# A change to a kernel

A Trainium2 kernel in raw Bass. Each change is traced through the code before it is run; then its result is given, and at the end why.

## The inputs

From the reference program:

~~~python
kernel_name = 'mk_gnn_resnorm_d4_gnn_r8_03eb74'
~~~

The reference program's inputs, by name, type and shape:

~~~text
x: float32 [1250, 1024]
src: int32 [21250]
dst: int32 [21250]
edge_type_8: int32 [21250]
L0_gnn_W: float32 [1024, 1024]
L0_gnn_b: float32 [1024]
L1_gnn_W_self0: float32 [1024, 1024]
L1_gnn_W_neigh0: float32 [1024, 1024]
L1_gnn_b0: float32 [1024]
L1_gnn_W_self1: float32 [1024, 1024]
L1_gnn_W_neigh1: float32 [1024, 1024]
L1_gnn_b1: float32 [1024]
L2_gnn_rms_w: float32 [1024]
L2_gnn_W_down: float32 [1024, 256]
L2_gnn_Wl: float32 [256, 256]
L2_gnn_Wr: float32 [256, 256]
L2_gnn_att: float32 [4, 64]
L2_gnn_W_up: float32 [256, 1024]
L3_gnn_weight: float32 [8, 1024, 1024]
L3_gnn_root: float32 [1024, 1024]
L3_gnn_bias: float32 [1024]
L3_gnn_w_gate: float32 [2048, 1024]
L3_gnn_b_gate: float32 [1024]
~~~

## The kernel

This version passes the check below. Parts that the changes do not touch are left out, as marked.

~~~python
from contextlib import ExitStack
import concourse.bass as bass
from concourse import mybir
F32 = mybir.dt.float32
F32R = mybir.dt.float32r
F16 = mybir.dt.float16
I32 = mybir.dt.int32
ALU = mybir.AluOpType
ACT = mybir.ActivationFunctionType
AX = mybir.AxisListType
N = 1250
D = 1024
NT = 10
EP = 125
ET = 170
NREL = 8
ROWS = [128] * 9 + [98]
HW = [640, 610]
HC = [[(0, 384), (384, 256)], [(0, 384), (384, 226)]]
CH = [(0, 418), (418, 416), (834, 416)]
# ... lines 21 to 25 left out
XS = 1024.0
# ... lines 27 to 32 left out
class Queue:
# ... lines 34 to 36 left out
    def wait(self, tok):
        sem, v = tok
        if v > self.seen.get(sem, 0):
            self.seen[sem] = v
            self.items.append(lambda e: e.wait_ge(sem.h, v))
    def put(self, fn, deps, sem, k):
        last = {}
        for s, v in deps:
            last[s] = max(v, last.get(s, 0))
        for t in last.items():
            self.wait(t)
        if sem is None:
            self.items.append(fn)
            return None
        sem.n += k
        self.items.append(lambda e: fn(e).then_inc(sem.h, k))
        return (sem, sem.n)
# ... lines 54 to 60 stand in the diff
        def sem(name):
# ... lines 62 to 69 stand in the diff
        X1 = dram("X1", (N, D))
        X2 = dram("X2", (N, D))
# ... lines 72 to 77 stand in the diff
        P, V, A, G = sem("P"), sem("V"), sem("A"), sem("G")
        dmas = []
        def dsem(name):
            s = sem(name)
            dmas.append(s)
            return s
        def pe(fn, *deps):
            return PE.put(fn, deps, P, 1)
        def dv(fn, *deps, chain=True):
            if chain:
                DV.wait((V, V.n))
            return DV.put(fn, deps, V, 1)
        def ac(fn, *deps):
            return AC.put(fn, deps, A, 1)
        def pl(fn, *deps):
            return PL.put(fn, deps, G, 1)
        def dma(q, s, o, i, *deps, scattered=False):
            return q.put(lambda e: e.dma_start(o, i, allow_slow_non_contiguous=scattered), deps, s, 16)
        def barrier(also=()):
            for q in (PE, DV, AC, SP):
                for s in (P, V, A, *bar_dmas, *also):
                    q.wait((s, s.n))
        banks = [ctx.enter_context(nc.psum_tensor(f"ps{i}", [128, 512], F32)) for i in range(8)]
        free = [[] for _ in range(8)]
        turn = [0]
        def bank(n=8):
            b = turn[0] % n
            turn[0] += 1
            return b, banks[b]
        def mm(b, ap, pairs, *deps):
            for t in (*free[b], *deps):
                PE.wait(t)
            n = len(pairs)
            for q, (l, r) in enumerate(pairs):
                f = (lambda e, l=l, r=r, q=q: e.matmul(ap, l, r, start=(q == 0), stop=(q == n - 1)))
                tok = PE.put(f, (), P if q == n - 1 else None, 1)
            return tok
        ident = at("ident", [128, 128], F32, 0)
# ... lines 116 to 130 left out
        rw = at("rw", [128, 8], F32, 17.625)
        brel = at("brel", [128, 8], F32, 17.65625)
        bg = at("bg", [128, 8], F32, 17.6875)
# ... lines 134 to 139 left out
        mvb = at("mvb", [128, NT, 2], F32, 18.28125)
        rsd = at("rsd", [128, NT], F32, 18.375)
        vpe = at("vpe", [128, NT], F32, 18.4375)
        nmr = at("nmr", [128, NT], F32, 18.5)
        stb = at("stb", [128, NT, 4, 6], F32, 18.5625)
        O = 19.5
# ... lines 146 to 161 left out
        s_e = dsem("s_e")
        for n, a in enumerate((src, dst, ety)):
            t_e = dma(SP, s_e, ei[:, n, :], a.rearrange("(p t) -> p t", t=ET))
        s_z0 = [dsem(f"s_z0{i}") for i in range(3)]
# ... lines 166 to 168 left out
        s_w0 = dsem("s_w0")
        wt = at("wt", [128, 8, D], F32, O + 40)
# ... lines 171 to 173 left out
        s_bc = dsem("s_bc")
        t_b = dma(SP, s_bc, bc[:, :], b0.rearrange("(a n) -> a n", a=1).broadcast_to([128, D]))
        s_z1 = dsem("s_z1")
# ... lines 177 to 189 left out
        def dedupe(w, t0, n):
            for g in range(t0, t0 + n, 4):
                ts = list(range(g, min(g + 4, t0 + n)))
                b, ps = bank()
                for t in free[b]:
                    PE.wait(t)
# ... lines 196 to 228 left out
        s_t0 = [dsem(f"s_t0{i}") for i in range(3)]
# ... lines 230 to 234 left out
        bar_dmas = []
        yraw = at("yraw", [128, NT, D], F32, O)
        t_ones = dv(lambda e: e.memset(mvb[:, :, :], 1.0), chain=False)
        more = (None for q in range(5) for _ in dedupe(1, 34 * q, 34))
# ... lines 239 to 249 left out
        for _ in more:
# ... lines 251 to 253 left out
        s_sl = [dsem(f"s_sl{i}") for i in range(5)]
# ... lines 255 to 274 left out
        s_bd = dsem("s_bd")
        for k in range(NT):
            t_bd = dma(SP, s_bd, BD[128 * k:128 * k + ROWS[k], :], bp[0:ROWS[k], k, :].bitcast(F32), t_bp)
        pv = psd[:, 0:20].rearrange("p (i c) -> p i c", c=2)
        dv(lambda e: e.tensor_copy(deg[:, 0:9], pv[:, 0:9, 0]), t_d)
        free[bd] = [dv(lambda e: e.tensor_copy(deg[0:98, 9:10], pv[0:98, 9:10, 0]))]
        def rsqrt(y, v, t, deps=()):
# ... lines 282 to 287 left out
        def stats(i, j, v, deps):
            return dv(lambda e: e.bn_stats(stb[0:ROWS[i], i, j, :], v), *deps, chain=False)
        def aggregate(i, n):
            r = ROWS[i]
            return dv(lambda e: e.bn_aggr(mvb[0:r, i, :], stb[0:r, i, 0:n, :].rearrange("p a b -> p (a b)")))
        def rstd(i0, i1):
            dv(lambda e: e.tensor_scalar(out=vpe[:, i0:i1], in0=mvb[:, i0:i1, 1], scalar1=LN_EPS, scalar2=None, op0=ALU.add))
            rsqrt(rsd[:, i0:i1], vpe[:, i0:i1], nmr[:, i0:i1])
            return dv(lambda e: e.scalar_tensor_tensor(out=nmr[:, i0:i1], in0=mvb[:, i0:i1, 0], scalar=-1.0,
                                                       in1=rsd[:, i0:i1], op0=ALU.mult, op1=ALU.mult))
# ... lines 298 to 311 left out
        xT = at("xT", [128, 8, N], F32, O)
        xtl = at("xtl", [128, 8, N], F32R, O)
        xth = at("xth", [128, 8, N], F32R, O + 39.25)
        am = at("am", [128, NT, N], F32R, O + 78.5)
        zt = [at(f"zt{i}", [128, D], F32, kb) for i, kb in enumerate((3, 11.75, O + 128, O + 132))]
        s_xr = [dsem(f"s_xr{i}") for i in range(4)]
        s_xo = [dsem(f"s_xo{i}") for i in range(4)]
        def transpose_rows(i, tile, deps, split):
            r = ROWS[i]
            for h in range(2):
                b, ps = bank()
                for t in (*free[b], *deps):
                    PE.wait(t)
                for m in range(4):
                    k = 4 * h + m
                    f = (lambda e, k=k, m=m, ps=ps: e.transpose(
                        ps[:, 128 * m:128 * m + r], tile[0:r, 128 * k:128 * k + 128], ident[0:r, 0:r]))
                    tok = PE.put(f, (), P if m == 3 else None, 1)
                pv = ps[:, :].rearrange("p (m c) -> p m c", m=4)[:, :, 0:r]
                s = (slice(None), slice(4 * h, 4 * h + 4), slice(128 * i, 128 * i + r))
                if split:
                    t = ac(lambda e, pv=pv, s=s: e.activation(xth[s], pv, ACT.Copy), tok)
                    free[b] = [dv(lambda e, pv=pv, s=s: e.tensor_tensor(xtl[s], pv, xth[s].bitcast(F32), ALU.subtract),
                                  t, chain=False)]
                else:
                    free[b] = [ac(lambda e, pv=pv, s=s: e.activation(xT[s], pv, ACT.Copy), tok)]
            return tok
        def turn_counts(d):
            r = ROWS[d]
            for g in range(3):
                b, ps = bank()
                ks = list(range(4 * g, min(4 * g + 4, NT)))
                for t in free[b]:
                    PE.wait(t)
# ... lines 346 to 410 left out
        s_wp = [dsem(f"s_wp{i}") for i in range(2)]
        s_ho = [dsem(f"s_ho{i}") for i in range(5)]
        s_tx = [dsem(f"s_tx{i}") for i in range(5)]
        wp_used = [[t_bp_read[9], t_bd], [t_bp_read[9], t_bd]]
        wb_used = [[t_bp_read[5], t_bd], [t_bp_read[7], t_bd]]
# ... lines 416 to 432 left out
        def sage(ws, wn, t_n, ready, finish):
            t_xi = {0: ready(0)}
            for q in range(4):
                for i in range(NT):
# ... lines 437 to 441 left out
                    t1 = ac(lambda e, i=i, r=r, ps=ps: e.activation(hhi[0:r, i, :], ps[0:r, 0:256], ACT.Copy), tok)
# ... lines 443 to 465 left out
        for q in (DV, AC, SP):
            for t in (*stores, t_bd):
                q.wait(t)
        t_b = load_bias(bb0, t_x1)
        t_z1 = fill_counts(2)
        s_tr = dsem("s_tr")
# ... lines 472 to 474 left out
        s_em = dsem("s_em")
# ... lines 476 to 503 left out
        s_lt = [dsem(f"s_lt{i}") for i in range(NL)]
# ... lines 505 to 518 left out
        zl = [at(f"zl{i}", [128, D], F32, kb) for i, kb in enumerate(
            (11.75, O + 147.5, O + 151.5, O + 155.5, O + 159.5, O + 179.5, O + 183.5))]
        NZ = len(zl)
        s_zl = [dsem(f"s_zl{i}") for i in range(NZ)]
        s_x2 = [dsem(f"s_x2{i}") for i in range(NZ)]
        t_zl, t_x2, z_rows = {}, {}, {}
# ... lines 525 to 555 left out
        def norm_x2(i, t):
            r, a = ROWS[i], i % NZ
            t_x2[i] = ac(lambda e: e.activation(zl[a][0:r, :], zl[a][0:r, :], ACT.Identity, scale=rsd[0:r, i:i + 1],
                                                bias=nmr[0:r, i:i + 1]), t_rs[i], *t)
            t_st[i] = dma(AC, s_x2[a], X2[128 * i:128 * i + r, :], zl[a][0:r, :], t_x2[i])
# ... lines 561 to 573 stand in the diff
        dma(SP, s_wd, rw[:, :], rmsw.rearrange("(k p) -> p k", p=128), scattered=True)
        dma(SP, s_wd, wd[:, :, :], wdown.rearrange("(k p) n -> p k n", p=128), t_l1)
        dma(SP, s_wd, wlr[:, 0, :, :], wl.rearrange("(k p) n -> p k n", p=128))
        dma(SP, s_wd, wlr[:, 1, :, :], wr.rearrange("(k p) n -> p k n", p=128))
        t_wd = dma(SP, s_wd, atb[:, :],
                   att.rearrange("h d -> (h d)").rearrange("(a n) -> a n", a=1).broadcast_to([128, 256]), t_l1)
        dv(lambda e: e.tensor_tensor(t10[:, :], rsd[:, :], rsd[:, :], ALU.mult))
# ... lines 581 to 590 stand in the diff
                t = dma(SP, s_zl[a], zl[a][0:r, :], ZD[128 * n:128 * n + r, :], t_p, t_st[i], *z_rows[n])
# ... lines 592 to 602 stand in the diff
        t_kept = [t_st[i] for i in range(NT)]
        t_on = dv(lambda e: e.memset(xlx[:, :, :, 64:65], 1.0), t_p, *t_kept)
        s_xl = dsem("s_xl")
        for i in range(NT):
            r = ROWS[i]
# ... lines 608 to 614 left out
            t0 = dv(lambda e, i=i, r=r, ps=ps: e.tensor_scalar(
# ... lines 616 to 629 left out
        for i0, i1, r in ((0, 9, 128), (9, 10, 98)):
            t_ed = diag_logits(dv, zg, zh, ed, atb, xlx, xrn, i0, i1, r, t_wd)
        s_ed = dsem("s_ed")
        diag = EM.rearrange("a (b h) -> (a b) h", h=4)
        for i in range(NT):
# ... lines 635 to 644 stand in the diff
        used = [[], []]
        LAG = 8
        def put_logits(t):
            PL.put(lambda e: e.indirect_dma_start(
# ... lines 649 to 654 stand in the diff
                tok = PL.put(lambda e, buf=buf, tab=tab, row=row, a=a, m=m, t=t: e.indirect_dma_start(
                    out=buf[a][:, m, :], out_offset=None, in_=tab,
                    in_offset=bass.IndirectOffsetOnAxis(ap=ei[:, row, t:t + 1], axis=0)),
                    (t_xl, *used[a]), s_g[a], 16)
            if m == NB - 1:
                last = logits(gl[a][:, :, :], gr[a][:, :, :],
                              ee[:, t - NB + 1:t + 1, :].rearrange("p m h -> p (m h)"), NB,
                              gl[a][:, :, :], gr[a][:, :, :], tok)
# ... lines 663 to 674 stand in the diff
        NPT = 11
        pt = [at(f"pt{i}", [128, 4, 128], F32, O + 128 + 2 * i) for i in range(NPT)]
        gn = at("gn", [128, NT, 256], F32, O + 160.25)
        gT = at("gT", [128, 2, N], F32, O + 170.25)
        wu = at("wu", [128, 2, D], F32, O + 180.25)
        mx = at("mx", [128, 2, 4], F32, O + 69.5)
        rd = at("rd", [128, 2, 4], F32, O + 69.5625)
        s_eb = [dsem(f"s_eb{i}") for i in range(2)]
        t_wu = dma(SP, s_wd, wu[:, :, :], wup.rearrange("(k p) n -> p k n", p=128))
        t_exp, t_eb, eb_used, t_max = {}, {}, [[], []], {}
        pt_used = [[] for _ in range(NPT)]
        pb_used = [[] for _ in range(6)]
        pturn = [0]
        parts_of, t_sum, t_gn = {}, {}, {}
        def load_logits(i):
            r, a = ROWS[i], i % 2
            t_eb[i] = dma(SP, s_eb[a], eb[a][0:r, :, :], EM[128 * i:128 * i + r, :].rearrange("p (s h) -> p s h", h=4),
# ... lines 692 to 694 left out
        s_nb = [dsem(f"s_nb{i}") for i in range(2)]
# ... lines 696 to 710 left out
        def turn_over(i, h):
            r, s = ROWS[i], (4 * i + h) % 6
            parts_of[i, h] = []
            for g in range(3):
                ks = list(range(4 * g, min(4 * g + 4, NT)))
                b, ps = bank(6)
                for t in (*free[b], t_exp[i, h]):
                    PE.wait(t)
# ... lines 719 to 724 left out
                for kk, rk in ([(ks, 128)] if g < 2 else [(ks[0:1], 128), (ks[1:2], 98)]):
                    m0 = kk[0] - ks[0]
                    pv = ps[0:rk, :].rearrange("p (m c) -> p m c", m=4)[:, m0:m0 + len(kk), 0:r]
# ... lines 728 to 743 left out
        def normalise(i):
            r, a, b = ROWS[i], i % 2, 6 + i % 2
            pv = banks[b][0:r, 0:260].rearrange("p (h c) -> p h c", h=4)
# ... lines 747 to 753 left out
        def turn_back(i):
            r = ROWS[i]
            b, ps = bank(6)
            for t in (*free[b], t_gn[i]):
                PE.wait(t)
            for k in range(2):
                f = (lambda e, k=k: e.transpose(
                    ps[:, 128 * k:128 * k + r], gn[0:r, i, 128 * k:128 * k + 128], ident[0:r, 0:r]))
                tok = PE.put(f, (), P if k == 1 else None, 1)
            free[b] = [ac(lambda e: e.activation(
                gT[:, :, 128 * i:128 * i + r], ps[:, 0:256].rearrange("p (k c) -> p k c", k=2)[:, :, 0:r], ACT.Copy), tok)]
        load_logits(0)
        load_logits(1)
        for h in range(4):
            maxima(0, h)
        exponentials(0, 0)
        exponentials(0, 1)
        heads = [(i, h) for i in range(NT) for h in range(4)]
        for g, (i, h) in enumerate(heads):
            turn_over(i, h)
            if g + 2 < len(heads):
# ... lines 775 to 792 left out
        s_2l = dsem("s_2l")
        t_2l = [dma(SP, s_2l, z3[i][0:ROWS[i], :], X2[128 * i:128 * i + ROWS[i], :], *eb_used[0],
                    *(eb_used[1] if i > 3 else ())) for i in range(NT)][-1]
        bar_dmas = [*s_eb, s_wd]
        barrier()
        mh = at("mh", [128, 8, 640], F32R, O)
        ml = at("ml", [128, 8, 640], F32R, O + 20)
        xh = at("xh", [128, NT, D], F16, O + 40)
        xo = at("xo", [128, NT, D], F16, O + 60)
        a16 = [at(f"a16{i}", [128, NT, 640], F16, O + 80 + 12.5 * i) for i in range(2)]
# ... lines 803 to 851 stand in the diff
                b, ps = bank()
                c = slice(512 * j, 512 * j + 512)
                tok = mm(b, ps[0:r, :], [(gT[:, k, 128 * i:128 * i + r], wu[:, k, c]) for k in range(2)], t_gT, t_wu)
                free[b] = [dv(lambda e, r=r, i=i, c=c, ps=ps: e.tensor_tensor(z3[i][0:r, c], ps[0:r, :], z3[i][0:r, c], ALU.add),
# ... lines 856 to 859 left out
            if i in (4, 9):
                t_rs = rstd(i - 4, i + 1)
                for q in range(i - 4, i + 1):
                    r = ROWS[q]
                    t1 = ac(lambda e, r=r, q=q: e.activation(z3[q][0:r, :], z3[q][0:r, :], ACT.Identity,
                                                             scale=rsd[0:r, q:q + 1], bias=nmr[0:r, q:q + 1]), t_rs)
                    t1 = ac(lambda e, r=r, q=q: e.mul(xh[0:r, q, :], z3[q][0:r, :], XS), t1)
# ... lines 867 to 872 stand in the diff
            t = dv(lambda e: e.tensor_tensor(ml[:, f, o0:o0 + cn], src_ap, mh[:, f, o0:o0 + cn].bitcast(F32),
                                             ALU.subtract), t, chain=False)
# ... lines 875 to 899 stand in the diff
            w_lo(n)
        def add_scaled(rel):
            def evac(o, c, c0, o0, cn, b, ps, tok):
                q = tmp_n[0] % 3
# ... lines 904 to 914 stand in the diff
                                                in_=a16[n % 2][:, :, 0:HW[halves[n][0]]].rearrange("p k d -> p d k"),
                                                axis=AX.X, op=ALU.add), t)
        t_as = total_counts(0, t_cnt)
        for n, (h, rel) in enumerate(halves):
            av = a16[n % 2]
# ... lines 920 to 933 left out
            for o in weigh(h, add_scaled(rel)):
                if n + 1 < len(halves):
                    if o < 5:
                        load_counts(n + 1, 2 * o)
# ... lines 938 to 948 stand in the diff
                for q, x in enumerate((xh, xo)):
                    PE.items.append(lambda e, m=m, i=i, r=r, q=q, x=x: e.matmul(
                        ps[:, 128 * m:128 * m + r], x[0:r, i, 128 * o:128 * o + 128], ident16[0:r, 0:r],
# ... lines 952 to 975 stand in the diff
                bx, px = bank()
                for t in free[bx]:
# ... lines 978 to 984 stand in the diff
                    op1=ALU.add), t, tx, chain=False)
                t3 = dv(lambda e: e.tensor_tensor(zz[q][:, 0:cn], zz[q][:, 0:cn], tmp[q][:, 0:cn], ALU.mult), t1, t2)
# ... lines 987 to 1029 stand in the diff
        @block.sync
        def _(e):
            SP.run(e)
        @block.tensor
        def _(e):
            PE.run(e)
        @block.vector
        def _(e):
            DV.run(e)
        @block.scalar
        def _(e):
            AC.run(e)
        @block.gpsimd
        def _(e):
            PL.run(e)
def diag_logits(dv, zg, zh, ed, atb, xlx, xrn, i0, i1, r, dep):
    for i in range(i0, i1):
        dv(lambda e, i=i: e.tensor_tensor(zg[0:r, i, :].rearrange("p (h d) -> p h d", h=4), xlx[0:r, i, :, 0:64],
                                          xrn[0:r, i, :].rearrange("p (h d) -> p h d", h=4), ALU.add), dep)
        dv(lambda e, i=i: e.scalar_tensor_tensor(out=zh[0:r, i, :], in0=zg[0:r, i, :], scalar=0.2, in1=zg[0:r, i, :],
                                                 op0=ALU.mult, op1=ALU.max))
        dv(lambda e, i=i: e.tensor_tensor(zg[0:r, i, :], zh[0:r, i, :], atb[0:r, :], ALU.mult))
        t = dv(lambda e, i=i: e.tensor_reduce(out=ed[0:r, i, :], in_=zg[0:r, i, :].rearrange("p (h d) -> p h d", h=4),
                                              axis=AX.X, op=ALU.add))
# ... lines 1054 to 1060 stand in the diff
    import concourse.bacc as bacc
    from concourse.bass_utils import run_bass_kernel_spmd
# ... lines 1063 to 1070 stand in the diff
            a = a[0] if len(a) == 1 else a
        a = np.ascontiguousarray(a)
        arrays[f"in_{name}"] = a
        args.append(nc.dram_tensor(f"in_{name}", a.shape, mybir.dt.from_np(a.dtype), kind="ExternalInput").ap())
    args.append(nc.dram_tensor("out_0", (N, D), F32, kind="ExternalOutput").ap())
# ... lines 1076 to 1078 left out
~~~

## The check

Each version is built for the chip and then run in the instruction-level simulator with its race detector on. The run must end, and the outputs must be finite and agree with the reference within bounds. A version can fail by a data race, a semaphore race, a deadlock, NaN or inf, wrong values, a read of memory that it has not written, or a refusal by the build. The simulator fills memory that was never written with NaN and refuses most reads of bytes that still belong to an earlier tile. The race detector takes semaphore waits and drains, with what follows from them, as order. Queue order serves between TensorE's matmuls and transposes, except in the row-tile case below; on another engine it does not order a compute instruction's write after an earlier compute instruction's read, whatever the distance. It also counts as data races, when nothing orders them, two engines on one PSUM bank and 32-partition quadrant, reads included; two matmuls from different row tiles of one tiling mode into one bank and quadrant; and two Pool instructions in which different Q7 cores both read or both write the same 16 partitions, the cores being counted from each operand's start partition. A wait on an engine's compute instruction covers its earlier compute instructions. Most reads of SBUF or PSUM bytes last written under another tensor's name are refused, padding included.

## Change 1, to the kernel above

~~~diff
--- before.py
+++ after.py
@@ -54,7 +54,7 @@
     def run(self, e):
         for f in self.items:
             f(e)
-def program(nc, x, xt, src, dst, ety, w0, b0, ws0, wn0, bb0, ws1, wn1, bb1, rmsw, wdown, wl, wr, att, wup,
+def program(nc, x, xt, src, dst, ety, w0, b0, ws0, wn0, bb0, ws1, wn1, bb1, rmsw, wdown, wl, wr, att, wup, wupt,
             wrel, root, bias, wgate, bgate, out):
     ctx = ExitStack()
     with ctx:
@@ -62,8 +62,8 @@
             return Sem(ctx.enter_context(nc.semaphore(name)))
         def at(name, shape, dt, kb):
             return nc.alloc_sbuf_tensor_at(name, shape, dt, offset=BASE + int(kb * KB))
-        def dram(name, shape):
-            return nc.dram_tensor(name, shape, F32, kind="Internal").ap()
+        def dram(name, shape, dt=F32):
+            return nc.dram_tensor(name, shape, dt, kind="Internal").ap()
         T0 = [dram(f"T0_{i}", (TPAD, N)) for i in range(3)]
         TR = dram("TR", (RPAD, N))
         EM = dram("EM", (TPAD, N * 4))
@@ -72,6 +72,9 @@
         HD = dram("HD", (N, D))
         ZD = dram("ZD", (N, D))
         BD = dram("BD", (N, N))
+        XW = dram("XW", (2, 8, 128, N))
+        WW = dram("WW", (2, 8, 128, 2, 2, 128))
+        GD = dram("GD", (2, 128, 2, 2, 640))
         XL = dram("XL", (N, 256))
         XR = dram("XR", (N, 256))
         PE, DV, AC, PL, SP = Queue(), Queue(), Queue(), Queue(), Queue()
@@ -561,13 +564,14 @@
         t_rs, t_st = {}, {}
         wd = at("wd", [128, 8, 256], F32, O + 127.5)
         wlr = at("wlr", [128, 2, 2, 256], F32, O + 135.5)
-        xd = at("xd", [128, 2, N], F32, O + 40)
+        xd = at("xd", [128, 2, N], F32, O + 94.5)
+        wds = at("wds", [128, 2, 8, 256], F32R, O + 78.5)
         xlx = at("xlx", [128, NT, 4, 65], F32, O + 150)
         xrn = at("xrn", [128, NT, 256], F32, O + 160.25)
         atb = at("atb", [128, 256], F32, O + 171)
-        zg = at("zg", [128, NT, 256], F32, O)
-        zh = at("zh", [128, NT, 256], F32, O + 10)
-        ed = at("ed", [128, NT, 4], F32, O + 20)
+        zg = at("zg", [128, NT, 256], F32, O + 104.5)
+        zh = at("zh", [128, NT, 256], F32, O + 114.5)
+        ed = at("ed", [128, NT, 4], F32, O + 187.5)
         s_wd = dsem("s_wd")
         sage(ws1, wn1, first, turn_h, finish_outer)
         t_l1 = (P, P.n)
@@ -581,10 +585,11 @@
         dv(lambda e: e.tensor_tensor(t10[:, :], t10[:, :], mvb[:, :, 1], ALU.mult))
         dv(lambda e: e.tensor_scalar(out=vpe[:, :], in0=t10[:, :], scalar1=RMS_EPS, scalar2=None, op0=ALU.add))
         t_rms = rsqrt(rms[:, :], vpe[:, :], t10[:, :])
-        t_wd2 = dv(lambda e: e.tensor_tensor(wd[:, :, :], wd[:, :, :], rw[:, :, None].broadcast_to([128, 8, 256]), ALU.mult),
-                   t_wd)
+        t = dv(lambda e: e.tensor_tensor(wd[:, :, :], wd[:, :, :], rw[:, :, None].broadcast_to([128, 8, 256]), ALU.mult), t_wd)
+        t = ac(lambda e: e.activation(wds[:, 0, :, :], wd[:, :, :], ACT.Copy), t)
+        t_wd2 = dv(lambda e: e.tensor_tensor(wds[:, 1, :, :], wd[:, :, :], wds[:, 0, :, :].bitcast(F32), ALU.subtract), t)
         for i in range(NT):
-            t_p = transpose_rows(i, zl[i % NZ], [t_x2[i]], False)
+            t_p = transpose_rows(i, zl[i % NZ], [t_x2[i]], True)
             n = i + NZ
             if n < NT:
                 r, a = ROWS[n], n % NZ
@@ -592,11 +597,13 @@
                 norm_x2(n, (t,))
             if i in (3, 6, 9):
                 c0, cn = CH[i // 3 - 1]
-                t_xt = (A, A.n)
+                t_xt = (V, V.n)
                 for o in range(2):
                     b, ps = bank()
-                    tok = mm(b, ps[:, 0:cn], [(wd[:, k, 128 * o:128 * o + 128], xT[:, k, c0:c0 + cn]) for k in range(8)],
-                             t_wd2, t_xt)
+                    oo = slice(128 * o, 128 * o + 128)
+                    tok = mm(b, ps[:, 0:cn], [p for k in range(8) for p in (
+                        (wds[:, 0, k, oo], xth[:, k, c0:c0 + cn]), (wds[:, 0, k, oo], xtl[:, k, c0:c0 + cn]),
+                        (wds[:, 1, k, oo], xth[:, k, c0:c0 + cn]))], t_wd2, t_xt)
                     free[b] = [ac(lambda e, o=o, c0=c0, cn=cn, ps=ps: e.activation(
                         xd[:, o, c0:c0 + cn], ps[:, 0:cn], ACT.Copy), tok)]
         t_xd = (A, A.n)
@@ -635,10 +642,103 @@
             r = ROWS[i]
             a0 = 128 * i * (N + 1)
             t_dg = dma(AC, s_ed, diag[a0:a0 + (r - 1) * (N + 1) + 1:N + 1, :], ed[0:r, i, :], t_ed, t_em)
+        def weights(tiles, raw, parts, sems, raw_used, parts_used):
+            t_raw, t_hi, t_w = {}, {}, {}
+            def load(n):
+                if n < len(tiles):
+                    t_raw[n] = dma(SP, sems[n % 3], raw[n % 3][:, :, :], tiles[n], *raw_used[n % 3])
+            def hi(n):
+                if n < len(tiles):
+                    t_hi[n] = ac(lambda e: e.activation(parts[n % 3][:, 0, :, :], raw[n % 3][:, :, :], ACT.Copy),
+                                 t_raw[n], *parts_used[n % 3])
+            def lo(n):
+                if n < len(tiles):
+                    t_w[n] = dv(lambda e: e.tensor_tensor(parts[n % 3][:, 1, :, :], raw[n % 3][:, :, :],
+                                                          parts[n % 3][:, 0, :, :].bitcast(F32), ALU.subtract),
+                                t_hi[n], chain=False)
+                    raw_used[n % 3] = [t_w[n]]
+            return load, hi, lo, t_w
+        wraw2 = [at(f"wraw2{i}", [128, 8, 128], F32, O + 172.25 + 4 * i) for i in range(3)]
+        whl2 = [at(f"whl2{i}", [128, 2, 8, 128], F32R, O + 78.5 + 8 * i) for i in range(3)]
+        wut = at("wut", [128, 8, 256], F32, O + 104.5)
+        wus = at("wus", [128, 2, 8, 256], F32R, O + 112.5)
+        ones = at("ones", [128, 128], F32, 0.5)
+        wmean = at("wmean", [128, 256], F32, 15.75)
+        xw_t = [at(f"xw_t{i}", [128, 418], F32, 1 + 1.65625 * i) for i in range(3)]
+        wa_t = at("wa_t", [128, 256], F32, 6)
+        wb_t = [at(f"wb_t{i}", [128, 2, 2, 128], F32R, 11.75 + 2 * i) for i in range(2)]
+        s_xw = [dsem(f"s_xw{i}") for i in range(3)]
+        s_ww = [dsem(f"s_ww{i}") for i in range(2)]
+        s_w2 = [dsem(f"s_w2{i}") for i in range(3)]
+        s_wut = dsem("s_wut")
+        dv(lambda e: e.memset(ones[:, :], 1.0))
+        t_early = [t_ed, (P, P.n), *t_kept]
+        tiles2 = [w[o] for w in (root, wgate[1]) for o in range(8)]
+        whl_used2 = [list(t_early) for _ in range(3)]
+        load2, hi2, lo2, t_w2 = weights(tiles2, wraw2, whl2, s_w2, [t_early] * 3, whl_used2)
+        tt_done = [(s, s.n) for s in (*s_ho, *s_tx)] + t_kept
+        t_wut = dma(SP, s_wut, wut[:, :, :], wupt, *t_early)
+        def meanwhile():
+            b, ps = bank()
+            tok = mm(b, ps[:, 0:256], [(ones[:, :], wut[:, k, :]) for k in range(8)], t_wut, (V, V.n))
+            free[b] = [dv(lambda e, ps=ps: e.tensor_scalar(out=wmean[:, :], in0=ps[:, 0:256], scalar1=1.0 / D, scalar2=None,
+                                                           op0=ALU.mult), tok, *tt_done, chain=False)]
+            t = dv(lambda e: e.tensor_tensor(wut[:, :, :], wut[:, :, :], wmean[:, None, :].broadcast_to([128, 8, 256]),
+                                             ALU.subtract))
+            t = ac(lambda e: e.activation(wus[:, 0, :, :], wut[:, :, :], ACT.Copy), t)
+            t_wus = dv(lambda e: e.tensor_tensor(wus[:, 1, :, :], wut[:, :, :], wus[:, 0, :, :].bitcast(F32), ALU.subtract), t)
+            for n in range(3):
+                load2(n)
+            for n in range(2):
+                hi2(n)
+                lo2(n)
+            xw_used = [tt_done] * 3
+            wa_used = list(tt_done)
+            wb_used = [tt_done] * 2
+            m = 0
+            yield
+            for n in range(16):
+                hi2(n + 2)
+                load2(n + 3)
+                w = whl2[n % 3]
+                b, ps = bank()
+                tok = mm(b, ps[:, 0:256], [p for k in range(8) for p in (
+                    (w[:, 0, k, :], wus[:, 0, k, :]), (w[:, 0, k, :], wus[:, 1, k, :]), (w[:, 1, k, :], wus[:, 0, k, :]))],
+                    t_w2[n], t_wus)
+                free[b] = [ac(lambda e, ps=ps: e.activation(wa_t[:, :], ps[:, 0:256], ACT.Copy), tok, *wa_used)]
+                t_wa = free[b][0]
+                for c0, cn in CH:
+                    a = m % 3
+                    m += 1
+                    b, ps = bank()
+                    tok = mm(b, ps[:, 0:cn], [p for k in range(8) for p in (
+                        (w[:, 0, k, :], xth[:, k, c0:c0 + cn]), (w[:, 0, k, :], xtl[:, k, c0:c0 + cn]),
+                        (w[:, 1, k, :], xth[:, k, c0:c0 + cn]))])
+                    free[b] = [ac(lambda e, ps=ps, a=a, cn=cn: e.activation(xw_t[a][:, 0:cn], ps[:, 0:cn], ACT.Copy),
+                                  tok, *xw_used[a])]
+                    xw_used[a] = [dma(AC, s_xw[a], XW[n // 8, n % 8, :, c0:c0 + cn], xw_t[a][:, 0:cn], free[b][0])]
+                b, ps = bank()
+                for t in (*free[b], t_wa):
+                    PE.wait(t)
+                for g in range(2):
+                    f = (lambda e, g=g, ps=ps: e.transpose(
+                        ps[:, 128 * g:128 * g + 128], wa_t[:, 128 * g:128 * g + 128], ident[:, :]))
+                    tok = PE.put(f, (), P if g else None, 1)
+                wa_used = [tok]
+                whl_used2[n % 3][:] = [tok]
+                a = n % 2
+                pv = ps[:, 0:256].rearrange("p (g c) -> p g c", g=2)
+                t = ac(lambda e, pv=pv, a=a: e.activation(wb_t[a][:, 0, :, :], pv, ACT.Copy), tok, *wb_used[a])
+                t = dv(lambda e, pv=pv, a=a: e.tensor_tensor(wb_t[a][:, 1, :, :], pv, wb_t[a][:, 0, :, :].bitcast(F32),
+                                                             ALU.subtract), t, *wb_used[a], chain=False)
+                free[b] = [t]
+                wb_used[a] = [dma(AC, s_ww[a], WW[n // 8, n % 8], wb_t[a][:, :, :, :].bitcast(F32), t)]
+                lo2(n + 2)
+                yield
         NB = 5
-        gl = [at(f"gl{i}", [EP, NB, 256], F32, O + 40 + 5 * i) for i in range(2)]
-        gr = [at(f"gr{i}", [EP, NB, 256], F32, O + 50 + 5 * i) for i in range(2)]
-        ee = at("ee", [EP, ET, 4], F32, O + 60)
+        gl = [at(f"gl{i}", [EP, NB, 256], F32, O + 129 + 5 * i) for i in range(2)]
+        gr = [at(f"gr{i}", [EP, NB, 256], F32, O + 139 + 5 * i) for i in range(2)]
+        ee = at("ee", [EP, ET, 4], F32, O + 184.5)
         s_g = [dsem(f"s_g{i}") for i in range(2)]
         s_sc = dsem("s_sc")
         t_ee = {}
@@ -649,6 +749,8 @@
                 out=diag, out_offset=bass.IndirectOffsetOnAxis(ap=adr[:, 0, t:t + 1], axis=0),
                 in_=ee[:, t, :], in_offset=None, bounds_check=TPAD * N - 1, oob_is_err=True),
                 (t_ee[t], t_dg, (s_sc, s_sc.n)), s_sc, 16)
+        other = meanwhile()
+        next(other)
         for t in range(ET):
             a, m = (t // NB) % 2, t % NB
             for buf, tab, row in ((gl, XL, 0), (gr, XR, 1)):
@@ -663,12 +765,13 @@
                 used[a] = [last]
                 for q in range(t - NB + 1, t + 1):
                     t_ee[q] = last
+                next(other, None)
             if t >= LAG:
                 put_logits(t - LAG)
         for t in range(ET - LAG, ET):
             put_logits(t)
         t_sc = (s_sc, s_sc.n)
-        bar_dmas = [s_wd, s_xl, s_ed, *s_g]
+        bar_dmas = [s_wd, s_xl, s_ed, *s_g, *s_xw, *s_ww]
         barrier()
         eb = [at(f"eb{i}", [128, N, 4], F32, O + 19.75 * i) for i in range(2)]
         pb = [at(f"pb{i}", [128, N], F32, O + 40 + 4.90625 * i) for i in range(6)]
@@ -803,49 +906,41 @@
         acc = at("acc", [128, 8, N], F32, O + 121)
         wraw = [at(f"wraw{i}", [128, 8, 128], F32, O + 160.25 + 4 * i) for i in range(3)]
         whl = [at(f"whl{i}", [128, 2, 8, 128], F32R, O + (105, 113, 172.25)[i]) for i in range(3)]
-        ar = [at(f"ar{i}", [128, 640], F32, 1 + 2.5 * i) for i in range(4)]
-        asum = at("asum", [128, 640], F32, O + 180.25)
-        ib = at("ib", [128, 640], F32, O + 182.75)
-        tmp = [at(f"tmp{i}", [128, 384], F32, 11 + 1.5 * i) for i in range(3)]
-        s_ar = [dsem(f"s_ar{i}") for i in range(4)]
+        NA = 3
+        ar = [at(f"ar{i}", [128, 640], F32, 1 + 2.5 * i) for i in range(NA)]
+        tmp = [at(f"tmp{i}", [128, 384], F32, 8.5 + 1.5 * i) for i in range(3)]
+        asum = at("asum", [128, 640], F32, 13)
+        ib = at("ib", [128, 640], F32, O + 180.25)
+        rsb = at("rsb", [128, N], F32, O + 182.75)
+        gs = at("gs", [128, 2, 2, 640], F32R, O + 92.5)
+        ws = [at(f"ws{i}", [128, 2, 2, 128], F32R, kb) for i, kb in enumerate((O + 102.5, 15.5, O + 168.25))]
+        s_ws = [dsem(f"s_ws{i}") for i in range(3)]
+        s_gd = dsem("s_gd")
+        s_acc = dsem("s_acc")
+        s_ar = [dsem(f"s_ar{i}") for i in range(NA)]
         s_wq = [dsem(f"s_wq{i}") for i in range(3)]
         s_br = dsem("s_br")
         dma(SP, s_br, brel[:, :], bias.rearrange("(k p) -> p k", p=128), scattered=True)
         t_br = dma(SP, s_br, bg[:, :], bgate.rearrange("(k p) -> p k", p=128), scattered=True)
-        ar_used = [[] for _ in range(4)]
+        ar_used = [[] for _ in range(NA)]
         a_free = [[], []]
         t_pad = [dv(lambda e, a=a: e.memset(a16[a][:, 9, :], 0.0), chain=False) for a in range(2)][-1]
         halves = [(h, rel) for rel in range(NREL) for h in range(2)]
         def load_counts(n, k):
-            (h, rel), q, rk = halves[n], (NT * n + k) % 4, ROWS[k]
+            (h, rel), q, rk = halves[n], (NT * n + k) % NA, ROWS[k]
             w = HW[h]
             t0 = dma(SP, s_ar[q], ar[q][0:rk, 0:w], TR[rel * N + 128 * k:rel * N + 128 * k + rk, 640 * h:640 * h + w],
                      t_tr, *ar_used[q])
             t = ac(lambda e: e.activation(a16[n % 2][0:rk, k, 0:w], ar[q][0:rk, 0:w], ACT.Copy), t0, t_pad, *a_free[n % 2])
             ar_used[q] = [t]
             return t
-        wlist = [wrel[rel, o] for h, rel in halves for o in range(8)]
-        wlist += [w[o] for _ in range(2) for w in (root, wgate[1], wgate[0]) for o in range(8)]
-        t_raw, t_hi, t_w = {}, {}, {}
+        wlist = [wrel[rel, o] for h, rel in halves for o in range(8)] + [wgate[0][o] for _ in range(2) for o in range(8)]
         raw_used = [[], [], []]
         whl_used = [[], [], []]
-        def w_load(n):
-            if n < len(wlist):
-                t_raw[n] = dma(SP, s_wq[n % 3], wraw[n % 3][:, :, :], wlist[n], *raw_used[n % 3])
-        def w_hi(n):
-            if n < len(wlist):
-                t_hi[n] = ac(lambda e: e.activation(whl[n % 3][:, 0, :, :], wraw[n % 3][:, :, :], ACT.Copy),
-                             t_raw[n], *whl_used[n % 3])
-        def w_lo(n):
-            if n < len(wlist):
-                t_w[n] = dv(lambda e: e.tensor_tensor(whl[n % 3][:, 1, :, :], wraw[n % 3][:, :, :],
-                                                      whl[n % 3][:, 0, :, :].bitcast(F32), ALU.subtract),
-                            t_hi[n], chain=False)
-                raw_used[n % 3] = [t_w[n]]
+        w_load, w_hi, w_lo, t_w = weights(wlist, wraw, whl, s_wq, raw_used, whl_used)
+        t_acc0 = dma(SP, s_acc, acc[:, :, :], XW[0].rearrange("o p n -> p o n"))
         for n in range(2):
             w_load(n)
-        ones = at("ones", [128, 128], F32, 0.5)
-        dv(lambda e: e.memset(ones[:, :], 1.0))
         for i in range(NT):
             r = ROWS[i]
             for j in range(2):
@@ -867,6 +962,53 @@
                     t_x3 = dv(lambda e, r=r, q=q: e.scalar_tensor_tensor(
                         out=xo[0:r, q, :], in0=z3[q][0:r, :], scalar=XS, in1=xh[0:r, q, :], op0=ALU.mult,
                         op1=ALU.subtract), t1, chain=False)
+        t_last = (P, P.n)
+        for g in range(3):
+            ks = list(range(4 * g, min(4 * g + 4, NT)))
+            b, ps = bank()
+            for m, i in enumerate(ks):
+                r = ROWS[i]
+                tok = mm(b, ps[:, 128 * m:128 * m + r], [(rsd[0:r, i:i + 1].broadcast_to([r, 128]), ident[0:r, 0:r])], t_rs)
+            w = sum(ROWS[i] for i in ks)
+            free[b] = [ac(lambda e, ps=ps, g=g, w=w: e.activation(rsb[:, 512 * g:512 * g + w], ps[:, 0:w], ACT.Copy), tok)]
+        t_rsb = free[b][0]
+        t_gs = dv(lambda e: e.tensor_tensor(gT[:, :, :], gT[:, :, :], rsb[:, None, :].broadcast_to([128, 2, N]), ALU.mult),
+                  t_rsb, chain=False)
+        t_xs = [pl(lambda e, o=o: e.tensor_tensor(acc[:, o, :], acc[:, o, :], rsb[:, :], ALU.mult), t_acc0, t_rsb)
+                for o in range(8)]
+        ws_n = [0]
+        ws_used = [[], [], [t_last]]
+        def load_ws(p, o):
+            n = ws_n[0] % 3
+            ws_n[0] += 1
+            return n, dma(PL, s_ws[n], ws[n][:, :, :, :], WW[p, o], *ws_used[n])
+        def up(n, o0, cn):
+            return [p for k in range(2) for p in ((ws[n][:, 0, k, :], gs[:, 0, k, o0:o0 + cn]),
+                                                  (ws[n][:, 0, k, :], gs[:, 1, k, o0:o0 + cn]),
+                                                  (ws[n][:, 1, k, :], gs[:, 0, k, o0:o0 + cn]))]
+        t_gd = ()
+        wsq = [load_ws(0, 0), load_ws(0, 1)]
+        for h in range(2):
+            hs = slice(640 * h, 640 * h + HW[h])
+            t = ac(lambda e, hs=hs, h=h: e.activation(gs[:, 0, :, 0:HW[h]], gT[:, :, hs], ACT.Copy), t_gs, (P, P.n), *t_gd)
+            t = dv(lambda e, hs=hs, h=h: e.tensor_tensor(gs[:, 1, :, 0:HW[h]], gT[:, :, hs],
+                                                         gs[:, 0, :, 0:HW[h]].bitcast(F32), ALU.subtract),
+                   t, (P, P.n), *t_gd, chain=False)
+            t_gd = (dma(SP, s_gd, GD[h, :, :, :, 0:HW[h]], gs[:, :, :, 0:HW[h]].bitcast(F32), t),)
+            for o in range(8):
+                n, t_ws = wsq.pop(0)
+                if 8 * h + o + 2 < 16:
+                    wsq.append(load_ws(0, (o + 2) % 8))
+                for o0, cn in HC[h]:
+                    b, ps = bank()
+                    tok = mm(b, ps[:, 0:cn], up(n, o0, cn), t_ws, t)
+                    av = acc[:, o, 640 * h + o0:640 * h + o0 + cn]
+                    free[b] = [dv(lambda e, ps=ps, o=o, cn=cn, av=av: e.scalar_tensor_tensor(
+                        out=av, in0=ps[:, 0:cn], scalar=brel[:, o:o + 1], in1=av, op0=ALU.add, op1=ALU.add),
+                        tok, t_xs[o], t_br, chain=False)]
+                ws_used[n] = [tok]
+        t_init = (P, P.n)
+        a_free[1] = [*t_gd, t_init]
         t_m = [[], []]
         def split_m(f, c, o0, cn, src_ap, *deps):
             t = ac(lambda e: e.activation(mh[:, f, o0:o0 + cn], src_ap, ACT.Copy), *deps)
@@ -875,25 +1017,27 @@
             t_m[c] = [t]
             return t
         step = [0]
-        def weigh(h, evac, *deps):
+        def weigh(h, evac, more=None, ready=None):
             for o in range(8):
                 n = step[0]
                 step[0] += 1
                 w_hi(n + 2)
-                w_load(n + 3) if n + 3 not in t_raw else None
+                w_load(n + 3)
                 hi, lo = whl[n % 3][:, 0], whl[n % 3][:, 1]
                 for c, (o0, cn) in enumerate(HC[h]):
                     b, ps = bank()
                     tok = mm(b, ps[:, 0:cn], [p for k in range(8) for p in (
                         (hi[:, k, :], mh[:, k, o0:o0 + cn]), (hi[:, k, :], ml[:, k, o0:o0 + cn]),
-                        (lo[:, k, :], mh[:, k, o0:o0 + cn]))], t_w[n], *t_m[c])
+                        (lo[:, k, :], mh[:, k, o0:o0 + cn]))] + (more(o, o0, cn) if more else []), t_w[n], *t_m[c],
+                        *(ready(o) if ready else ()))
                     evac(o, c, 640 * h + o0, o0, cn, b, ps, tok)
                 whl_used[n % 3] = [tok]
                 w_lo(n + 2)
                 yield o
         tmp_n = [0]
         t_acc = {}
-        raw_used[2] = [t_x3]
+        raw_used[2] = [t_gs, t_init]
+        whl_used[2] = [t_gs, *t_gd]
         w_load(2)
         for n in range(2):
             w_hi(n)
@@ -904,11 +1048,7 @@
                 tmp_n[0] += 1
                 t = dv(lambda e: e.tensor_tensor(tmp[q][:, 0:cn], ps[:, 0:cn], ib[:, o0:o0 + cn], ALU.mult), tok, chain=False)
                 free[b] = [t]
-                if rel == 0:
-                    dv(lambda e: e.tensor_scalar(out=acc[:, o, c0:c0 + cn], in0=tmp[q][:, 0:cn], scalar1=brel[:, o:o + 1],
-                                                 scalar2=None, op0=ALU.add), t, t_br, t_x3)
-                else:
-                    dv(lambda e: e.tensor_tensor(acc[:, o, c0:c0 + cn], tmp[q][:, 0:cn], acc[:, o, c0:c0 + cn], ALU.add), t)
+                dv(lambda e: e.tensor_tensor(acc[:, o, c0:c0 + cn], tmp[q][:, 0:cn], acc[:, o, c0:c0 + cn], ALU.add), t)
             return evac
         def total_counts(n, t):
             return dv(lambda e: e.tensor_reduce(out=asum[:, 0:HW[halves[n][0]]],
@@ -938,11 +1078,28 @@
                         t_cnt = load_counts(n + 1, 2 * o + 1)
                     if o == 6:
                         t_as = total_counts(n + 1, t_cnt)
-        zx = at("zx", [128, 8, 640], F32, O + 80)
-        zz = [at(f"zz{i}", [128, 384], F32, 1 + 1.5 * i) for i in range(3)]
-        on = [at(f"on{i}", [128, D], F32, O + 80 + 4 * i) for i in range(5)]
-        s_out = dsem("s_out")
-        t_out = ()
+        gs2 = at("gs2", [128, 2, 2, 640], F32R, O + 92.5)
+        on = [at(f"on{i}", [128, D], F32, O + 80 + 4 * i) for i in range(3)]
+        on_end = [at(f"on_end{i}", [128, D], F32, O + 4 * i) for i in range(5)]
+        zz = [at(f"zz{i}", [128, 384], F32, 13 + 1.5 * i) for i in range(3)]
+        xs = [at(f"xs{i}", [128, 640], F32, 1 + 2.5 * i) for i in range(3)]
+        ws = [at(f"wt{i}", [128, 2, 2, 128], F32R, O + (102.5, 180.25)[i]) for i in range(2)]
+        s_xs = [dsem(f"s_xs{i}") for i in range(3)]
+        s_out = [dsem(f"s_out{i}") for i in range(8)]
+        ws_used = [[(P, P.n), (V, V.n)] for _ in range(2)]
+        xs_used = [[(A, A.n)] for _ in range(3)]
+        gs_used = [(P, P.n)]
+        on_used = [[] for _ in range(3)]
+        gate_n = [0]
+        t_xw = {}
+        def gate_load(h, o):
+            n = gate_n[0]
+            gate_n[0] += 1
+            q, a, w = n % 2, n % 3, HW[h]
+            t0 = dma(PL, s_ws[q], ws[q][:, :, :, :], WW[1, o], *ws_used[q])
+            t1 = dma(SP, s_xs[a], xs[a][:, 0:w], XW[1, o, :, 640 * h:640 * h + w], *xs_used[a])
+            t_xw[h, o] = q, a, t0, pl(lambda e: e.tensor_tensor(xs[a][:, 0:w], xs[a][:, 0:w], rsb[:, 640 * h:640 * h + w],
+                                                               ALU.mult), t1)
         def x_turned(o, tiles, ps):
             for m, i in enumerate(tiles):
                 r = ROWS[i]
@@ -952,24 +1109,14 @@
                         start=(q == 0), stop=(q == 1))) if (m, q) != (len(tiles) - 1, 1) else None
             return PE.put(lambda e: e.matmul(ps[:, 128 * m:128 * m + r], x[0:r, i, 128 * o:128 * o + 128],
                                              ident16[0:r, 0:r], start=False, stop=True), (), P, 1)
+        prior = ()
         for h in range(2):
             tiles = [[5 * h, 5 * h + 1, 5 * h + 2], [5 * h + 3, 5 * h + 4]]
-            for f in range(8):
-                for c, (o0, cn) in enumerate(HC[h]):
-                    b, ps = bank()
-                    for t in free[b]:
-                        PE.wait(t)
-                    tok = x_turned(f, tiles[c], ps)
-                    free[b] = [split_m(f, c, o0, cn, ps[:, 0:cn], tok)]
-            def add_root(o, c, c0, o0, cn, b, ps, tok):
-                free[b] = [dv(lambda e: e.scalar_tensor_tensor(
-                    out=acc[:, o, c0:c0 + cn], in0=ps[:, 0:cn], scalar=1.0 / XS, in1=acc[:, o, c0:c0 + cn],
-                    op0=ALU.mult, op1=ALU.add), tok)]
-                t_acc[o, c] = free[b][0]
-            def keep_zx(o, c, c0, o0, cn, b, ps, tok):
-                free[b] = [dv(lambda e: e.tensor_scalar(
-                    out=zx[:, o, o0:o0 + cn], in0=ps[:, 0:cn], scalar1=1.0 / XS, scalar2=bg[:, o:o + 1],
-                    op0=ALU.mult, op1=ALU.add), tok, *t_out, t_br, chain=False)]
+            t_g2 = dma(PL, s_gd, gs2[:, :, :, 0:HW[h]], GD[h, :, :, :, 0:HW[h]], *gs_used)
+            gate_load(h, 0)
+            gate_load(h, 1)
+            def more(o, o0, cn):
+                return up(t_xw[h, o][0], o0, cn)
             def gate(o, c, c0, o0, cn, b, ps, tok):
                 q = tmp_n[0] % 3
                 tmp_n[0] += 1
@@ -978,7 +1125,12 @@
                     PE.wait(t)
                 tx = x_turned(o, tiles[c], px)
                 t = ac(lambda e: e.activation(tmp[q][:, 0:cn], acc[:, o, c0:c0 + cn], ACT.Tanh), (V, V.n))
-                t1 = dv(lambda e: e.tensor_tensor(zz[q][:, 0:cn], ps[:, 0:cn], zx[:, o, o0:o0 + cn], ALU.add), tok, chain=False)
+                xa = xs[t_xw[h, o][1]]
+                t1 = dv(lambda e: e.scalar_tensor_tensor(
+                    out=zz[q][:, 0:cn], in0=ps[:, 0:cn], scalar=bg[:, o:o + 1], in1=xa[:, o0:o0 + cn], op0=ALU.add,
+                    op1=ALU.add), tok, t_xw[h, o][3], chain=False)
+                xs_used[t_xw[h, o][1]] = [t1]
+                ws_used[t_xw[h, o][0]] = [tok]
                 free[b] = [t1]
                 t2 = dv(lambda e: e.scalar_tensor_tensor(
                     out=tmp[q][:, 0:cn], in0=px[:, 0:cn], scalar=-1.0 / XS, in1=tmp[q][:, 0:cn], op0=ALU.mult,
@@ -987,43 +1139,48 @@
                 free[bx] = [dv(lambda e: e.scalar_tensor_tensor(
                     out=acc[:, o, c0:c0 + cn], in0=px[:, 0:cn], scalar=2.0 / XS, in1=zz[q][:, 0:cn], op0=ALU.mult,
                     op1=ALU.add), t3)]
-            for o in weigh(h, add_root):
-                pass
-            for o in weigh(h, keep_zx):
-                pass
             for f in range(8):
                 for c, (o0, cn) in enumerate(HC[h]):
-                    split_m(f, c, o0, cn, acc[:, f, 640 * h + o0:640 * h + o0 + cn], t_acc[f, c], (P, P.n))
-            for o in weigh(h, gate):
-                pass
+                    split_m(f, c, o0, cn, acc[:, f, 640 * h + o0:640 * h + o0 + cn], (V, V.n), (P, P.n), *prior)
+            for o in weigh(h, gate, more=more, ready=lambda o: (t_xw[h, o][2], t_g2)):
+                if o + 2 < 8:
+                    gate_load(h, o + 2)
+            gs_used = [(P, P.n)]
             t_r = (V, V.n)
-            for m, i in enumerate(range(5 * h, 5 * h + 5)):
-                r = ROWS[i]
-                for j in range(2):
-                    b, ps = bank()
-                    for t in (*free[b], t_r):
-                        PE.wait(t)
-                    for q in range(4):
-                        f = (lambda e, q=q, j=j, ps=ps, i=i, r=r: e.transpose(
-                            ps[0:r, 128 * q:128 * q + 128], acc[:, 4 * j + q, 128 * i:128 * i + r], ident[:, :]))
-                        tok = PE.put(f, (), P if q == 3 else None, 1)
-                    t = ac(lambda e, j=j, ps=ps, r=r, m=m: e.activation(
-                        on[m][0:r, 512 * j:512 * j + 512], ps[0:r, :], ACT.Copy), tok, t_r)
-                    free[b] = [t]
-                    stats(i, j, on[m][0:r, 512 * j:512 * j + 512], (t,))
-                aggregate(i, 2)
-            t_rs = rstd(5 * h, 5 * h + 5)
-            for m, i in enumerate(range(5 * h, 5 * h + 5)):
-                r = ROWS[i]
-                if m % 2:
-                    t = ac(lambda e, r=r, i=i, m=m: e.activation(
-                        on[m][0:r, :], on[m][0:r, :], ACT.Identity, scale=rsd[0:r, i:i + 1], bias=nmr[0:r, i:i + 1]),
-                        t_rs, (A, A.n))
-                else:
-                    t = dv(lambda e, r=r, i=i, m=m: e.tensor_scalar(
-                        out=on[m][0:r, :], in0=on[m][0:r, :], scalar1=mvb[0:r, i, 0:1], scalar2=rsd[0:r, i:i + 1],
-                        op0=ALU.subtract, op1=ALU.mult), (A, A.n), chain=False)
-                t_out = (dma(SP, s_out, out[128 * i:128 * i + r, :], on[m][0:r, :], t),)
+            for batch in ((0, 1, 2), (3, 4)) if h == 0 else ((0, 1, 2, 3, 4),):
+                for m in batch:
+                    i = 5 * h + m
+                    r, to = ROWS[i], on[m % 3] if h == 0 else on_end[m]
+                    for j in range(2):
+                        b, ps = bank()
+                        for t in (*free[b], t_r):
+                            PE.wait(t)
+                        for q in range(4):
+                            f = (lambda e, q=q, j=j, ps=ps, i=i, r=r: e.transpose(
+                                ps[0:r, 128 * q:128 * q + 128], acc[:, 4 * j + q, 128 * i:128 * i + r], ident[:, :]))
+                            tok = PE.put(f, (), P if q == 3 else None, 1)
+                        t = ac(lambda e, j=j, ps=ps, r=r, to=to: e.activation(
+                            to[0:r, 512 * j:512 * j + 512], ps[0:r, :], ACT.Copy), tok, t_r, *(on_used[m % 3] if h == 0 else ()))
+                        free[b] = [t]
+                        stats(i, j, to[0:r, 512 * j:512 * j + 512], (t,))
+                    aggregate(i, 2)
+                t_rs = rstd(5 * h + batch[0], 5 * h + batch[-1] + 1)
+                for m in batch:
+                    i = 5 * h + m
+                    r, to = ROWS[i], on[m % 3] if h == 0 else on_end[m]
+                    if m % 2:
+                        t = ac(lambda e, r=r, i=i, to=to: e.activation(
+                            to[0:r, :], to[0:r, :], ACT.Identity, scale=rsd[0:r, i:i + 1], bias=nmr[0:r, i:i + 1]),
+                            t_rs, (A, A.n))
+                    else:
+                        t = dv(lambda e, r=r, i=i, to=to: e.tensor_scalar(
+                            out=to[0:r, :], in0=to[0:r, :], scalar1=mvb[0:r, i, 0:1], scalar2=rsd[0:r, i:i + 1],
+                            op0=ALU.subtract, op1=ALU.mult), (A, A.n), chain=False)
+                    n = m % 3 if h == 0 else 3 + m
+                    t = dma(SP, s_out[n], out[128 * i:128 * i + r, :], to[0:r, :], t)
+                    if h == 0:
+                        on_used[m % 3] = [t]
+            prior = ()
         for s in dmas:
             SP.wait((s, s.n))
         block = ctx.enter_context(nc.Block())
@@ -1054,7 +1211,7 @@
     return t
 _INS = ["x", "x_t", "src", "dst", "edge_type_8", "L0_gnn_W", "L0_gnn_b", "L1_gnn_W_self0", "L1_gnn_W_neigh0", "L1_gnn_b0",
         "L1_gnn_W_self1", "L1_gnn_W_neigh1", "L1_gnn_b1", "L2_gnn_rms_w", "L2_gnn_W_down", "L2_gnn_Wl", "L2_gnn_Wr",
-        "L2_gnn_att", "L2_gnn_W_up", "L3_gnn_weight", "L3_gnn_root", "L3_gnn_bias", "L3_gnn_w_gate", "L3_gnn_b_gate"]
+        "L2_gnn_att", "L2_gnn_W_up", "W_up_t", "L3_gnn_weight", "L3_gnn_root", "L3_gnn_bias", "L3_gnn_w_gate", "L3_gnn_b_gate"]
 _TILED = ("L1_gnn_W_self0", "L1_gnn_W_neigh0", "L1_gnn_W_self1", "L1_gnn_W_neigh1", "L3_gnn_weight", "L3_gnn_root", "L3_gnn_w_gate")
 def kernel(**inputs):
     import numpy as np
@@ -1063,8 +1220,8 @@
     nc = bacc.Bacc("TRN2", target_bir_lowering=False, num_devices=1)
     arrays, args = {}, []
     for name in _INS:
-        a = np.asarray(inputs["x" if name == "x_t" else name])
-        if name in ("x_t", "L0_gnn_W"):
+        a = np.asarray(inputs[{"x_t": "x", "W_up_t": "L2_gnn_W_up"}.get(name, name)])
+        if name in ("x_t", "L0_gnn_W", "W_up_t"):
             a = a.T.reshape(8, 128, -1).transpose(1, 0, 2)
         if name in _TILED:
             a = a.reshape(-1, 8, 128, 8, 128).transpose(0, 3, 2, 1, 4)
~~~

### Trace

1. Hunks in order.
 - Header, `dram`: `wupt` argument, dtype argument, new DRAM XW, WW, GD.
 - Layer 2 front: `xd` at O+94.5, `wds` at O+78.5, `zg`/`zh`/`ed` moved; the down projection becomes a three-term split over `xth`/`xtl`.
 - `weights`, `meanwhile`: `wraw2`, `whl2`, `wut`, `wus`, `ones`, `wmean`, `xw_t`, `wa_t`, `wb_t`, semaphores s_xw, s_ww, s_w2, s_wut; `gl`, `gr`, `ee` moved; the barrier gains s_xw and s_ww.
 - Layer 3 front: `ar` has 3 slots; `tmp`, `asum`, `ib` move; new `rsb`, `gs`, `ws`; `acc` loaded from XW[0].
 - After the z3 loop: `rsb`, scaled `gT`, Pool multiplies, `load_ws`, `up`, initial accumulation, GD store.
 - `weigh` gains `more`/`ready`; `add_scaled` always adds.
 - Tail: `gs2`, `wt0`/`wt1`, `xs`, `on`, `on_end`, `gate_load`, new gate and output batches; the root and keep_zx passes go.
 - Input list and host transpose for `W_up_t`.

2. Does `wds` (16 KiB, O+78.5 to O+94.5) land on `am` while the layer still reads it? The ACT copy waits on a DV op that waits `t_wd`. Its DMA queue carries `t_l1 = (P, P.n)`, taken after `sage(...)`. The `am` reads are over. `xd` spans O+94.5 to O+104.27 and `zg` starts at O+104.5, so they are disjoint.

3. Are `xth`/`xtl` complete when the first chunk runs at i = 3? Chunk (0, 418) needs columns through 417; four row tiles give 512. The second needs up to 833, and i = 6 gives 896. The third needs 1249, and i = 9 gives it. `t_xt = (V, V.n)` follows the DV subtract, which waited on the ACT copy. Both halves are covered.

4. The concurrent phase: `whl2` spans O+78.5 to O+102.5 over `wds` and `xd`, `wut` O+104.5 to O+112.5, `wus` O+112.5 to O+128.5, `gl` from O+129. The first users wait `t_early`, holding `t_ed` and a PE token taken after the projections. `wraw2` ends at O+184.25 and `ee` begins at O+184.5, ending at O+187.16; `ed` is at O+187.5. `gr` ends at O+149 and `xlx` starts at O+150. The old `zl` tiles in that range are fenced by `t_kept`, which is in both `t_early` and `t_on`. No collision is found.

5. Trips of `meanwhile`. Setup loads tiles 0, 1, 2 and splits 0 and 1. Trip n = 0 does hi2(2), load2(3) into raw slot 0, whose `raw_used[0]` is `[t_w[0]]`, then lo2(2). Trip n = 7: hi2(9) writes slot 0, whose `whl_used2[0]` was set to trip 6's `tok`. Trip n = 15: hi2(17) and load2(18) fall under `n < len(tiles)` = 16 and do nothing. ACT and DV writes of `wb_t` both wait `*wb_used[a]`. There are 34 `next(other, None)` calls for 16 trips, so all of them are queued before the barrier. s_xw and s_ww are in `bar_dmas`, so SP's XW[0] load comes after the stores.

6. Layer 3 addresses. `a16[1]` lies at O + 80 + 12.5 = O+92.5, size 10 × 640 × 2 = 12800 bytes, to O+105. A row k takes 1.25 KiB, so row 9 is O+103.75 to O+105. `gs` is 10240 bytes, O+92.5 to O+102.5, rows 0 to 7. `ws[0]` is 2 × 2 × 128 × 4 = 2048 bytes at O+102.5, ending O+104.5. It therefore covers row 8 and O+103.75 to O+104.5 of row 9, which is columns 0 to 383, on all 128 partitions.

7. Who writes row 9 beforehand? `t_pad = [dv(lambda e, a=a: e.memset(a16[a][:, 9, :], 0.0), ...)]` is issued before the z3 loop. `load_ws(0, 0)` comes later, on PL, after `t_xs`, which waited `t_rsb`; that chain goes through PE and `t_rs`, and the chained DV ops behind `t_rs` follow the memset. So the order is definite: zeros first, then weight bytes under the name `ws0`. It is no race, but the padding is lost.

8. Is the padding restored? `load_counts(1, 9)` has `rk = ROWS[9]` = 98 and writes `a16[1][0:98, 9, 0:610]`. Partitions 98 to 127 in columns 0 to 383 keep `ws0` bytes. `a_free[1] = [*t_gd, t_init]` only orders the overwriting. No printed line memsets row 9 again. The omitted lines after `av = a16[n % 2]` belong to the old kernel, which had no such overlap.

9. Who reads them? `total_counts(1, t_cnt)` reduces `a16[n % 2][:, :, 0:HW[halves[n][0]]]` = `a16[1][:, :, 0:610]` over k on all 128 partitions. That takes in row 9, partitions 98 to 127, columns 0 to 383, last written under `ws0`. The check refuses such a read, padding included. This occurs on every schedule, at o == 6 of the first half.

10. Buffer 0 for comparison: `a16[0]` spans O+80 to O+92.5 and nothing new is written there between the memset and its use. `total_counts(0, ...)` closes well.

11. The tail has the same kind of question. `up` reads `gs[:, 0, k, ...]`. Its `ws` is rebound to `wt0`/`wt1`, so the closure follows. `gs` is not rebound: the reload writes `gs2[:, :, :, 0:HW[h]]` from GD at the same bytes. The gate matmuls, through `more`, read under the name `gs` bytes last written under `gs2`. Ordering by `t_g2` holds, yet the name differs, so this is a second refused read, later than step 9.

12. Remaining places. `rsb` and `ib` overlay `wu`: the `rsb` copy waits PE tokens later than the wu matmuls. `ws[2]` over `gn`/`wraw[2]` has `t_last`, and `raw_used[2] = [t_gs, t_init]` guards `gT` and that slot. `acc` is loaded after the barrier and z3 appears to lie in the eb area, though its allocation is left out. The `rsd` broadcast operand against `ident` yields the per-column row of scales.

13. Weighing: no race is established earlier. The first certain fault is the overwritten pad of `a16[1]`, read by the reduction of counts for half 1 while it still holds `ws0` data; the `gs`/`gs2` mismatch follows. If names were ignored, the garbage pad could instead give wrong sums, a weaker alternative. The forecast is a refused read of another tile's bytes.

Verdict before the run: it reads memory that it has not written, or goes out of bounds (chance of passing: 3 in 100).

### Result

The version read memory that it had not written, or went out of bounds.

~~~text
RuntimeError: Attempt to read data for sbuf tensor ee_152 (id: 109) accessed memory that's potentially conflicting with
  - wu_174 (line 64, 
~~~

## Trying a fix

The message says that a read of `ee` met bytes of `wu`. Id 109 is `ee_152`'s; line 64, the allocation inside `at`, is given for `wu_174`, and the rest is cut. Change 1 moved `ee` to O+184.5 through O+187.16; `wu` spans O+180.25 to O+188.25. The scatters in `put_logits` read `ee` and raise `s_sc`. The barrier omits `s_sc`, and the `t_wu` load has no dependency, so it can overwrite `ee` under the last scatters. It must wait `t_sc`; moving a tile would need unseen space. Two other reuses of bytes, from steps 8 to 9 and 11, are mended too: `ws0` destroys padding of `a16[1]`, needing a fresh memset after `t_init`, and `up` reads `gs` where `gs2` was loaded.

~~~diff
--- before.py
+++ after.py
@@ -784,5 +784,5 @@
         rd = at("rd", [128, 2, 4], F32, O + 69.5625)
         s_eb = [dsem(f"s_eb{i}") for i in range(2)]
-        t_wu = dma(SP, s_wd, wu[:, :, :], wup.rearrange("(k p) n -> p k n", p=128))
+        t_wu = dma(SP, s_wd, wu[:, :, :], wup.rearrange("(k p) n -> p k n", p=128), t_sc)
         t_exp, t_eb, eb_used, t_max = {}, {}, [[], []], {}
         pt_used = [[] for _ in range(NPT)]
@@ -983,5 +983,5 @@
             ws_n[0] += 1
             return n, dma(PL, s_ws[n], ws[n][:, :, :, :], WW[p, o], *ws_used[n])
-        def up(n, o0, cn):
+        def up(n, o0, cn, gs=gs):
             return [p for k in range(2) for p in ((ws[n][:, 0, k, :], gs[:, 0, k, o0:o0 + cn]),
                                                   (ws[n][:, 0, k, :], gs[:, 1, k, o0:o0 + cn]),
@@ -1010,4 +1010,5 @@
         t_init = (P, P.n)
         a_free[1] = [*t_gd, t_init]
+        t_pad = dv(lambda e: e.memset(a16[1][:, 9, :], 0.0), *a_free[1])
         t_m = [[], []]
         def split_m(f, c, o0, cn, src_ap, *deps):
@@ -1117,5 +1118,5 @@
             gate_load(h, 1)
             def more(o, o0, cn):
-                return up(t_xw[h, o][0], o0, cn)
+                return up(t_xw[h, o][0], o0, cn, gs2)
             def gate(o, c, c0, o0, cn, b, ps, tok):
                 q = tmp_n[0] % 3
~~~

With `t_sc`, every scatter has finished before `wu` is written, and no scatter depends on SP's later work, so no deadlock follows. The memset comes after the last `ws0` matmul, and `load_counts` reads the rebound `t_pad` when called. The `gs` default keeps early uses on the old tile, while the gate uses `gs2`. The remaining risk is a later fault: the run stopped before layer 3, and left-out lines may reuse bytes such as those of `ones`. Chance of passing: 72 in 100.

The patched version stopped with an error in the simulator.

~~~text
RuntimeError: Attempt to update semaphore #183 s_gd in software dma but it must start at 0 and instead its value is 32
~~~

### A second try, on top of the first

The first fault is gone: the `ee` conflict no longer stops the run, which now reaches a tail DMA with another fault that it had hidden. The message concerns semaphore 183, `s_gd`, at a software DMA. Change 1 stores GD on SP once for each `h` through `s_gd`; two increments of 16 make the stated 32. Then the `t_g2` load issues on PL, whose DMAs are software DMAs, with the same `s_gd`. The Trainium skill's DMA page asks for a dedicated semaphore that is 0 at its first DMA use. The loads therefore need one of their own, and keeping PL preserves the cast into `F32R`. Among printed uses, `s_ws`, `s_g` and `s_sc` stay on PL, while `s_xs` and `s_acc` stay on SP, so none mixes queues.

~~~diff
--- before.py
+++ after.py
@@ -917,4 +917,5 @@
         s_ws = [dsem(f"s_ws{i}") for i in range(3)]
         s_gd = dsem("s_gd")
+        s_gs2 = dsem("s_gs2")
         s_acc = dsem("s_acc")
         s_ar = [dsem(f"s_ar{i}") for i in range(NA)]
@@ -1114,5 +1115,5 @@
         for h in range(2):
             tiles = [[5 * h, 5 * h + 1, 5 * h + 2], [5 * h + 3, 5 * h + 4]]
-            t_g2 = dma(PL, s_gd, gs2[:, :, :, 0:HW[h]], GD[h, :, :, :, 0:HW[h]], *gs_used)
+            t_g2 = dma(PL, s_gs2, gs2[:, :, :, 0:HW[h]], GD[h, :, :, :, 0:HW[h]], *gs_used)
             gate_load(h, 0)
             gate_load(h, 1)
~~~

The two GD stores keep `s_gd`, and the software loads begin on `s_gs2` at 0. Their order after the stores still holds: `a_free[1]` carries `t_gd`, and the PE count in `gs_used` comes later. Each load's token is waited by the gate matmuls through `ready`, and the next load waits for those matmuls. One more semaphore should fit. What remains is a possible late fault in the tail or a race in left-out lines. Chance of passing: 80 in 100.

The patched version passed the check.

The run confirms the separate `s_gs2`, with the check alone (the patched version was not run on a chip). The `t_sc` wait and `s_gs2` cure their faults and keep the whole change. Given up is the overlap of the `wu` load with the last scatters. No run tested the `a16[1]` memset or the `gs2` argument alone. The early memset of `a16[1]` is now redundant and could be cut.

## Why change 1 failed

The barrier orders only what it names, with what follows from those waits: P, V, A and `bar_dmas`, on PE, DV, AC and SP. PL's scatters answer to a semaphore outside that list, and at least the last LAG = 8 are queued after the last gather. Before the change the same unguarded load was harmless, because `ee` stood at O + 60. A chip could be harmed too (not run): the Trainium skill's page on DMA bandwidth and descriptors gives the completion semaphore as the order that a kernel author has between DMAs, and the scatters and the `wu` load are on different queues with no such wait between them, so weights could be scattered as logits.

The second fault has another rule: a semaphore that SP's DMAs have raised, and that no longer stands at 0, cannot serve a first software DMA on PL, however well the two are ordered.

The trace in hindsight. The forecast outcome was reached by a wrong cause. Step 4 computed that `ee` ends "at O+187.16" but compared it only with tiles of its own phase and earlier ones and ended "No collision is found". Step 13 is false in "The first certain fault is the overwritten pad": the unfenced `wu` load comes before any layer 3 access. Step 12 handled what overlays `wu` and not what `wu` overlays.

Steps 6 to 9 (pad of `a16[1]`) and step 11 (`gs2` against `gs`) recount correctly, but no run showed either fault: both were mended in the first try, and the patched version has neither. Step 8 set aside left-out lines. Step 11 looked at the order of the GD reload, and no step asked whether `s_gd`, already raised from SP, could serve it on PL.

To carry over. When a change moves a buffer, compare its new range with the tiles of the next phase too, and check that the barrier or another wait orders the first overwriting access after the buffer's last reader, which here takes a wait on `s_sc`. Give software DMAs a semaphore that still stands at 0 when the first of them uses it, whatever else might have raised it.
